# A change to a kernel

A Trainium2 kernel in Tile for eight cores. Each change is traced through the code before it is run; then its result is given, and at the end why.

## The reference

~~~python
import numpy as np
import jax
import jax.numpy as jnp
def _softmax(x, axis=-1):
    return jax.nn.softmax(x, axis=axis)
def _gelu(x):
    return jax.nn.gelu(x, approximate=True)
def _silu(x):
    return jax.nn.silu(x)
def _sigmoid(x):
    return jax.nn.sigmoid(x)
def _layernorm(x, axis=-1, eps=1e-05):
    m = jnp.mean(x, axis=axis, keepdims=True)
    v = jnp.var(x, axis=axis, keepdims=True)
    return (x - m) / jnp.sqrt(v + eps)
def _scatter_add(tgt, idx, src, axis=0):
    return tgt.at[idx].add(src)
def _segment_sum(src, seg, n):
    return jax.ops.segment_sum(src, seg, n)
kernel_name = 'mk_flamingo_gated_d1_seqx_r8_f744bf'
def setup_float32(seed: int=0):
    np.random.seed(seed)
    _w = jnp.asarray
    def _rec_inputs():
        import jax
        import jax.numpy as jnp
        _rk = jax.random.key(0)
        x = 7.22e-05 + 1 * jax.random.normal(jax.random.fold_in(_rk, 1), (32, 128, 128), jnp.float32)
        _lenS = 128 - jax.random.randint(jax.random.fold_in(_rk, 7), (32,), 0, max(1, 128 // 4) + 1, jnp.int32)
        _lenS2 = 128 - jax.random.randint(jax.random.fold_in(_rk, 8), (32,), 0, max(1, 128 // 4) + 1, jnp.int32)
        _ctx_1024P = jax.random.normal(jax.random.fold_in(_rk, 11), (32, 16, 128), jnp.float32)
        _ctx_1024c = jax.random.dirichlet(jax.random.fold_in(_rk, 511), 0.3 * jnp.ones((16,), jnp.float32), (32, 128))
        _ctx_1024t = jnp.einsum('bsk,bkd->bsd', _ctx_1024c, _ctx_1024P)
        _ctx_1024t = _ctx_1024t * jax.lax.rsqrt(jnp.mean(jnp.square(_ctx_1024t)) + 1e-12) * 0.953939
        ctx_1024 = 4.13588e-05 + 0.999923 * (_ctx_1024t + 0.3 * jax.random.normal(jax.random.fold_in(_rk, 611), (32, 128, 128), jnp.float32))
        _g = jax.random.normal(jax.random.fold_in(_rk, 9001), (2, 1), jnp.float32)
        _g = jnp.sign(_g) * jnp.maximum(jnp.abs(_g), 1.0) + (_g == 0) * 1.0
        g_xattn = _g[0]
        g_ffn = _g[1]
        return (x, ctx_1024, g_xattn, g_ffn)
    x, ctx_1024, g_xattn, g_ffn = _rec_inputs()
    def _L0_xattn_setup():
        import jax, jax.numpy as jnp
        import numpy as np
        D_MODEL = 128
        H = 16
        D_K = D_MODEL // H
        key = jax.random.key(0)
        ks = jax.random.split(key, 8)
        B, S = (4, 256)
        q = jax.random.normal(ks[0], (B, S, D_MODEL), dtype=jnp.float32)
        k = jax.random.normal(ks[1], (B, S, D_MODEL), dtype=jnp.float32)
        v = jax.random.normal(ks[2], (B, S, D_MODEL), dtype=jnp.float32)
        scale = 1.0 / np.sqrt(D_MODEL)
        W_q = jax.random.normal(ks[3], (H, D_MODEL, D_K), dtype=jnp.float32) * scale
        W_k = jax.random.normal(ks[4], (H, D_MODEL, D_K), dtype=jnp.float32) * scale
        W_v = jax.random.normal(ks[5], (H, D_MODEL, D_K), dtype=jnp.float32) * scale
        W_o = jax.random.normal(ks[6], (D_MODEL, H * D_K), dtype=jnp.float32) * scale
        b_o = jax.random.normal(ks[7], (D_MODEL,), dtype=jnp.float32) * 0.01
        return {'q': q, 'k': k, 'v': v, 'W_q': W_q, 'W_k': W_k, 'W_v': W_v, 'W_o': W_o, 'b_o': b_o}
    _L0_xattn_all = _L0_xattn_setup()
    _L0_xattn_in = {k: v for k, v in _L0_xattn_all.items() if k in ('W_q', 'W_k', 'W_v', 'W_o', 'b_o')}
    del _L0_xattn_all
    def _L0_ffn_setup():
        import jax, jax.numpy as jnp
        import numpy as np
        EMB = 128
        FF = 4 * EMB
        def _ternary(w):
            scale = jnp.maximum(jnp.mean(jnp.abs(w)), 1e-08)
            w_t = jnp.clip(jnp.round(w / scale), -1.0, 1.0)
            return w + jax.lax.stop_gradient(w_t - w)
        key = jax.random.key(0)
        kx, k1, k2, kb1, kb2 = jax.random.split(key, 5)
        x = jax.random.normal(kx, (4, 256, EMB), dtype=jnp.float32)
        lim1 = 1.0 / np.sqrt(EMB)
        lim2 = 1.0 / np.sqrt(FF)
        W1 = jax.random.uniform(k1, (FF, EMB), jnp.float32, -lim1, lim1)
        b1 = jax.random.uniform(kb1, (FF,), jnp.float32, -lim1, lim1)
        W2 = jax.random.uniform(k2, (EMB, FF), jnp.float32, -lim2, lim2)
        b2 = jax.random.uniform(kb2, (EMB,), jnp.float32, -lim2, lim2)
        return {'x': x, 'W1': W1, 'b1': b1, 'W2': W2, 'b2': b2}
    _L0_ffn_all = _L0_ffn_setup()
    _L0_ffn_in = {k: v for k, v in _L0_ffn_all.items() if k in ('W1', 'b1', 'W2', 'b2')}
    del _L0_ffn_all
    return {'x': x, 'ctx_1024': ctx_1024, 'g_xattn': g_xattn, 'g_ffn': g_ffn, 'L0_xattn_W_q': _L0_xattn_in['W_q'], 'L0_xattn_W_k': _L0_xattn_in['W_k'], 'L0_xattn_W_v': _L0_xattn_in['W_v'], 'L0_xattn_W_o': _L0_xattn_in['W_o'], 'L0_xattn_b_o': _L0_xattn_in['b_o'], 'L0_ffn_W1': _L0_ffn_in['W1'], 'L0_ffn_b1': _L0_ffn_in['b1'], 'L0_ffn_W2': _L0_ffn_in['W2'], 'L0_ffn_b2': _L0_ffn_in['b2']}
def reference_float32(x, ctx_1024, g_xattn, g_ffn, L0_xattn_W_q, L0_xattn_W_k, L0_xattn_W_v, L0_xattn_W_o, L0_xattn_b_o, L0_ffn_W1, L0_ffn_b1, L0_ffn_W2, L0_ffn_b2):
    import jax
    import jax.numpy as jnp
    def _L0_xattn_ref(q, k, v, W_q, W_k, W_v, W_o, b_o):
        import jax, jax.numpy as jnp
        import numpy as np
        D_MODEL = 128
        H = 16
        D_K = D_MODEL // H
        qh = jnp.einsum('bsd,hdk->hbsk', q, W_q)
        kh = jnp.einsum('bsd,hdk->hbsk', k, W_k)
        vh = jnp.einsum('bsd,hdk->hbsk', v, W_v)
        scores = jnp.einsum('hbsk,hbtk->hbst', qh, kh) / jnp.sqrt(jnp.asarray(D_K, qh.dtype))
        attn = jax.nn.softmax(scores, axis=-1)
        out = jnp.einsum('hbst,hbtk->hbsk', attn, vh)
        out = jnp.transpose(out, (1, 2, 0, 3)).reshape(q.shape[0], q.shape[1], H * D_K)
        return out @ W_o.T + b_o
    def _L0_ffn_ref(x, W1, b1, W2, b2):
        import jax, jax.numpy as jnp
        import numpy as np
        EMB = 128
        FF = 4 * EMB
        def _ternary(w):
            scale = jnp.maximum(jnp.mean(jnp.abs(w)), 1e-08)
            w_t = jnp.clip(jnp.round(w / scale), -1.0, 1.0)
            return w + jax.lax.stop_gradient(w_t - w)
        h = jnp.einsum('bsd,fd->bsf', x, _ternary(W1)) + b1
        h = jax.nn.gelu(h, approximate=False)
        out = jnp.einsum('bsf,df->bsd', h, _ternary(W2)) + b2
        return out
    x = x + jnp.tanh(g_xattn[0]) * _L0_xattn_ref(_layernorm(x, axis=-1), ctx_1024, ctx_1024, L0_xattn_W_q, L0_xattn_W_k, L0_xattn_W_v, L0_xattn_W_o, L0_xattn_b_o)
    x = x + jnp.tanh(g_ffn[0]) * _L0_ffn_ref(_layernorm(x, axis=-1), L0_ffn_W1, L0_ffn_b1, L0_ffn_W2, L0_ffn_b2)
    return x
_drawn_inputs = setup_float32
def setup_float32(seed=0):
    import zlib
    import numpy as np
    out = dict(_drawn_inputs(seed))
    spreads = {}
    factors = {'L0_xattn_b_o': 7.742, 'L0_ffn_b1': 8.0, 'L0_ffn_b2': 200.0}
    for name, (base, spread) in spreads.items():
        noise = np.random.default_rng([zlib.crc32(name.encode()), seed]).standard_normal(out[name].shape)
        drawn = base * np.exp(spread * noise) if base else spread * noise
        out[name] = jnp.asarray(drawn.astype(out[name].dtype))
    for name, factor in factors.items():
        out[name] = (out[name] * factor).astype(out[name].dtype)
    return out
def setup_inputs():
    return {k: jnp.asarray(v).astype(jnp.bfloat16) for k, v in setup_float32(0).items()}
def reference(**inputs):
    out = reference_float32(**{k: v.astype(jnp.float32) for k, v in inputs.items()})
    return jax.tree.map(lambda v: v.astype(jnp.bfloat16), out)
~~~

## The kernel

This version passes the check below.

~~~python
import contextlib
import concourse.bass as bass
import concourse.tile as tile
from concourse import mybir
from concourse.libnrt import get_dma_mask_from_physical, logical_to_physical_core_id
BF16 = mybir.dt.bfloat16
F32 = mybir.dt.float32
ACT = mybir.ActivationFunctionType
ALU = mybir.AluOpType
AX = mybir.AxisListType
NB = 4
S = 128
D = 128
H = 16
DK = 8
EPS = 1e-5
SCALE = 1.0 / 8.0**0.5
ORDER = """
    mf nident bn0 m4 sel4 aggr0 eps0 ctr rstd0 wtr ccopy qapply0 bn1 1 qtr0 wcopy bn2 aggr1 aggr2
    wsum0 eps1 3 kmm0 bn3 kmm1 rstd1 qcopy0 aggr3 vmm kcopy0 eps2 qmm0 qmm0b tanh qapply1 rstd2
    qmaska qmask0 qmaskb vcopy wsum1 qapply3 14 scores0 kcopy1 qtr1 wthrmm1 exp0 qapply2 qcopy1
    wthr1 qmm1 scores1 bog qmask1 w2negb obase0 qtr2 exp1 pv0 qcopy2 scores2 w2posb qmm2 wotr exp2
    scores3 woprep qmask2 w2nega pv1 exp3 recip0 scores4 w2posa norm0 qmask3 pv2 exp4 pv3 scores5
    recip1 norm1 otr0 wthrmm0 exp5 ocopy0 scores6 wthr0 w1pos omm0 otr1 pv4 w1neg keep0 pv5 exp6
    ocopy1 scores7 lbn0 recip2 laggr0 norm2 obase1 leps0 omm1 exp7 otr2 pv6 lrstd0 ocopy2 obase2
    recip3a omm2 norm3a lbn2 table pv7 lbn1 wback0 laggr2 recip3b leps2 norm3 lrstd2 laggr1 obase3
    leps1 lapply0 otr3 wback1 wout0 lrstd1 lapply2 ltr0 ocopy3 fb0 lapply1 wout1 ltr2 omm3 lcopy0
    fb1 lbn3 keep1 f10 keep2 lcopy2 laggr3 ltr1 keep3 fb2 leps3 gelu0 lcopy1 fb3 lrstd3 f11 f20
    lapply3 gelu1 f12 fin0 ltr3 gelu2 lcopy3 f21 f13 fin1 f22 gelu3 fin2 f23 fin3
"""
def input_shard_spec():
    eight = ("core_a", "core_b", "hbm")
    return {"x": (eight, None, None), "ctx_1024": (eight, None, None)}
def kernel(tc: tile.TileContext, ins: dict, outs: list) -> None:
    nc = tc.nc
    x, ctx = ins["x"], ins["ctx_1024"]
    out = outs[0]
    Pool = mybir.EngineType.Pool
    SP = mybir.EngineType.SP
    PE, DVE, ACTE = mybir.EngineType.PE, mybir.EngineType.DVE, mybir.EngineType.Activation
    with (
        tc.sbuf_pool(name="const", bufs=1) as const,
        tc.sbuf_pool(name="work", bufs=2) as work,
        tc.psum_pool(name="ps_m", bufs=2) as ps_m,
        tc.psum_pool(name="ps_1", bufs=1) as ps_1,
        contextlib.ExitStack() as stack,
        tc.manual_schedule(engines={PE, DVE, ACTE, Pool, SP}),
    ):
        pools = {"s": stack.enter_context(tc.psum_pool(name="ps_s", bufs=2))}
        ps_s = pools["s"]
        def late_bank(shape, name):
            if "t" not in pools:
                stack.close()
                pools["t"] = stack.enter_context(tc.psum_pool(name="ps_t", bufs=4))
            return pools["t"].tile(shape, F32, name=name, tag="t")
        def bank(shape, dt, name):
            return ps_m.tile(shape, dt, name=name, tag="m")
        xr = const.tile([S, NB, D], BF16, name="xr")
        cr = const.tile([128, 4, D], BF16, name="cr")
        wqkv = const.tile([128, D * DK], BF16, name="wqkv")
        w3 = [ins[f"L0_xattn_W_{n}"].rearrange("h d k -> h (d k)") for n in "qkv"]
        gt = const.tile([128, 2], BF16, name="gt")
        w1n = const.tile([128, 4, D], BF16, name="w1n")
        w2n = const.tile([128, 512], BF16, name="w2n")
        won = const.tile([128, 128], BF16, name="won")
        bo = const.tile([1, 128], BF16, name="bo")
        bias = const.tile([128, 3, 128], BF16, name="bias")
        ones = const.tile([128, 128], BF16, name="ones")
        nc.vector.memset(ones[:], 1.0)
        warm = const.tile([128, 1], F32, name="warm")
        nc.vector.memset(warm[:], 0.0)
        nc.scalar.activation(warm[:], warm[:], ACT.Exp)
        nhalf = const.tile([128, NB], F32, name="nhalf")
        nc.vector.memset(nhalf[:], -0.5)
        onesf = const.tile([128, 128], F32, name="onesf")
        nc.vector.memset(onesf[:], 1.0)
        nc.vector.memset(wqkv[32:64, :], 0.0)
        nc.vector.memset(wqkv[64:128, :], 0.0)
        nc.vector.memset(bias[:], 0.0)
        nc.gpsimd.dma_start(out=cr[:], in_=ctx.rearrange("b (q i) d -> (b q) i d", i=4))
        nc.sync.dma_start(out=xr[:, 0, :], in_=x[0])
        nc.sync.dma_start(out=wqkv[0:16, :], in_=w3[0])
        nc.sync.dma_start(out=wqkv[16:32, :], in_=w3[1])
        nc.sync.dma_start(out=wqkv[32:48, :], in_=w3[2])
        nc.sync.dma_start(out=xr[:, 1:NB, :], in_=x[1:NB].rearrange("b s d -> s b d"))
        nc.sync.dma_start(out=w1n[:], in_=ins["L0_ffn_W1"].rearrange("(c p) d -> p c d", p=128))
        nc.sync.dma_start(out=w2n[:], in_=ins["L0_ffn_W2"][:, :])
        nc.sync.dma_start(out=won[:], in_=ins["L0_xattn_W_o"][:, :])
        nc.sync.dma_start(out=gt[:, 0:1], in_=ins["g_xattn"][:].partition_broadcast(128))
        nc.sync.dma_start(out=gt[:, 1:2], in_=ins["g_ffn"][:].partition_broadcast(128))
        nc.sync.dma_start(out=bo[:], in_=ins["L0_xattn_b_o"][:].unsqueeze(0))
        nc.sync.dma_start(out=bias[0:4, 0, :], in_=ins["L0_ffn_b1"][:].rearrange("(c p) -> c p", c=4))
        nc.sync.dma_start(out=bias[0:1, 1, :], in_=ins["L0_ffn_b2"][:].unsqueeze(0))
        ident = const.tile([128, 128], BF16, name="ident")
        nc.gpsimd.affine_select(
            out=ident[:], in_=ones[:], compare_op=ALU.is_equal, fill=0.0,
            base=0, pattern=[[-1, 128]], channel_multiplier=1,
        )
        mk = const.tile([128, 4, 4], BF16, name="mk")
        nc.gpsimd.affine_select(
            out=mk[:], in_=ones[:, 0:16].rearrange("p (j g) -> p j g", j=4), compare_op=ALU.is_ge, fill=0.0,
            base=0, pattern=[[-8, 4], [-32, 4]], channel_multiplier=1,
        )
        nc.gpsimd.affine_select(
            out=mk[:], in_=mk[:], compare_op=ALU.is_ge, fill=0.0,
            base=7, pattern=[[8, 4], [32, 4]], channel_multiplier=-1,
        )
        mf = const.tile([128, 4], F32, name="mf")
        m4 = const.tile([128, 4, S], BF16, name="m4")
        sel4 = const.tile([128, 4, 128], BF16, name="sel4")
        vau = const.tile([128, NB, H, DK + 1], BF16, name="vau")
        spare = ps_s.tile([128, 2, 512], F32, name="spare", tag="s")
        def spin(n):
            for _ in range(n):
                nc.tensor.matmul(spare[:, 0, 0:128], ones[:], ones[:], start=True, stop=True)
        st1 = const.tile([128, NB, 6], F32, name="st1")
        mv1 = const.tile([128, NB, 2], F32, name="mv1")
        rs1 = const.tile([128, NB], F32, name="rs1")
        xn = const.tile([128, NB, D], BF16, name="xn")
        qbd = [const.tile([128, 4, S], BF16, name=f"qbd{b}") for b in range(NB)]
        def bn(st, src, b):
            nc.vector.bn_stats(st[:, b, :], src[:, b, :])
        def aggr(st, mv, b):
            nc.vector.bn_aggr(mv[:, b, :], st[:, b, :])
        def eps(mv, lo, hi):
            nc.vector.tensor_scalar(out=mv[:, lo:hi, 1], in0=mv[:, lo:hi, 1], scalar1=EPS, scalar2=None, op0=ALU.add)
        def rstd(rs, mv, lo, hi):
            nc.gpsimd.tensor_tensor(out=rs[:, lo:hi], in0=mv[:, lo:hi, 1], in1=nhalf[:, lo:hi], op=ALU.pow)
        def ln_apply(dst, src, b, mv, rs, eng=None):
            (eng or nc.vector).tensor_scalar(
                out=dst, in0=src, scalar1=mv[:, b, 0:1], scalar2=rs[:, b : b + 1],
                op0=ALU.subtract, op1=ALU.mult,
            )
        def tr(src, name):
            p = bank([128, 128], BF16, name)
            nc.tensor.transpose(p[:], src, ident[:])
            return p
        pairs = {0: (0,), 1: (1,), 2: (2, 3)}
        xnT = [const.tile([128, len(p), S], BF16, name=f"xnT{b}") for b, p in pairs.items()]
        qs = {}
        def q_apply(b, eng=None):
            ln_apply(xn[:, b, :], xr[:, b, :], b, mv1, rs1, eng)
        def q_tr(b):
            qs[b] = bank([128, len(pairs[b]), S], BF16, "pxt")
            for i, bb in enumerate(pairs[b]):
                nc.tensor.transpose(qs[b][:, i, :], xn[:, bb, :], ident[:])
        def q_copy(b):
            nc.vector.tensor_copy(xnT[b][:], qs[b][:])
        def q_mm(b):
            qs[b] = bank([128, len(pairs[b]), S], F32, "pq")
            nc.tensor.matmul(qs[b][:], wt[0], xnT[b][:], start=True, stop=True)
        def q_mask(b, lo=0, hi=4):
            q, i = (qs[2], b - 2) if b > 1 else (qs[b], 0)
            nc.vector.tensor_tensor(
                out=qbd[b][:, lo:hi], in0=q[:, i].unsqueeze(1).to_broadcast([128, hi - lo, S]), in1=m4[:, lo:hi],
                op=ALU.mult,
            )
        wt3 = const.tile([128, 3, H, DK], BF16, name="wt3")
        wt = [wt3[:, i].rearrange("d h k -> d (h k)") for i in range(3)]
        def chunk_mask():
            nc.vector.tensor_copy(m4[:], mf[:].unsqueeze(2).to_broadcast([128, 4, S]))
        pT = const.tile([128, NB, H, S], BF16, name="pT")
        x1 = const.tile([128, NB, D], F32, name="x1")
        rec = const.tile([128, NB, H], F32, name="rec")
        units = {}
        def scores(u):
            b, gg = divmod(u, 2)
            ps = ps_s.tile([128, 2, 4, S], F32, name="ps", tag="s")
            units[u] = ps
            if u:
                nc.tensor.matmul(ps[:, 0, 0:2], ones[:], m4[:, 0:2], start=True, stop=True)
            for i in range(2):
                g = 2 * gg + i
                nc.tensor.matmul(
                    ps[:, i], kT[32 * g : 32 * g + 32, b, :], qbd[b][32 * g : 32 * g + 32, :, :], start=True, stop=True
                )
        def expu(u):
            b, gg = divmod(u, 2)
            nc.scalar.activation(
                pT[:, b, 8 * gg : 8 * gg + 8, :], units.pop(u)[:].rearrange("t i j s -> t (i j) s"), ACT.Exp, scale=SCALE
            )
        def pv_unit(u):
            b, gg = divmod(u, 2)
            for h in range(8 * gg, 8 * gg + 8):
                nc.tensor.matmul(po[:, b % 2, h, :], pT[:, b, h, :], vau[:, b, h, :], start=True, stop=True)
        os_ = [const.tile([128, H, DK], BF16, name=f"o{b}") for b in range(NB)]
        def recip(b, lo=0, hi=H):
            nc.vector.reciprocal(rec[:, b, lo:hi], po[:, b % 2, lo:hi, DK])
        def norm(b, lo=0, hi=H):
            nc.vector.tensor_tensor(
                out=os_[b][:, lo:hi, :], in0=po[:, b % 2, lo:hi, 0:DK],
                in1=rec[:, b, lo:hi].unsqueeze(2).to_broadcast([128, hi - lo, DK]), op=ALU.mult,
            )
        oT = [const.tile([128, 128], BF16, name=f"oT{b}") for b in range(NB)]
        ot = {}
        def o_base(b):
            nc.tensor.matmul(x1p[b], ident[:], xr[:, b, :], start=True, stop=False)
            nc.tensor.matmul(x1p[b], ones[:], bias[:, 2, :], start=False, stop=False)
        def o_tr(b):
            ot[b] = tr(os_[b][:].rearrange("s h k -> s (h k)"), "pot")
        def o_copy(b):
            nc.vector.tensor_copy(oT[b][:], ot[b][:])
        def o_mm(b):
            nc.tensor.matmul(x1p[b], oT[b][:], woT[:], start=False, stop=True)
        st2 = const.tile([128, NB, 6], F32, name="st2")
        mv2 = const.tile([128, NB, 2], F32, name="mv2")
        rs2 = const.tile([128, NB], F32, name="rs2")
        mine = [const.tile([128, D], BF16, name=f"mine{b}") for b in range(NB)]
        xT2 = [const.tile([128, S], BF16, name=f"xT2{b}") for b in range(NB)]
        hid = {}
        xn2 = [const.tile([128, D], BF16, name=f"xn2{b}") for b in range(NB)]
        f1t = {}
        def l_apply(b):
            ln_apply(xn2[b][:], x1p[b], b, mv2, rs2)
        def l_tr(b):
            f1t[b] = tr(xn2[b][:], "pxt2")
        def l_copy(b):
            nc.vector.tensor_copy(xT2[b][:], f1t[b][:])
        def keep(b):
            nc.scalar.copy(x1[:, b, :], x1p[b])
        def fb(b):
            hid[b] = late_bank([128, 4, S], "ph")[:]
            nc.tensor.matmul(hid[b], bias[:, 0, :], sel4[:], start=True, stop=False)
        def f1(b):
            for c in range(4):
                nc.tensor.matmul(hid[b][:, c, :], w1T[:, c, :], xT2[b][:], start=False, stop=c == 3)
        def gelu(b):
            hT = const.tile([128, 4, S], BF16, name=f"hT{b}")
            nc.scalar.activation(hT[:], hid[b], ACT.Gelu)
            hid[b] = hT
        def f2(b):
            pf = bank([128, D], F32, "pf")
            nc.tensor.matmul(pf[:], ones[:], bias[:, 1, :], start=True, stop=False)
            for c in range(4):
                nc.tensor.matmul(pf[:], hid[b][:, c, :], w2T[:, c, :], start=False, stop=c == 3)
            hid[b] = pf
        def fin(b):
            nc.vector.scalar_tensor_tensor(
                out=mine[b][:], in0=hid[b][:], scalar=tg[:, 1:2], in1=x1[:, b, :], op0=ALU.mult, op1=ALU.add
            )
        wn = [w1n[:].rearrange("p c d -> p (c d)"), w2n[:]]
        rsum = const.tile([128, 2], F32, name="rsum")
        wabs = const.tile([128, 512], BF16, name="wabs")
        th = const.tile([128, 2], F32, name="th")
        nth = const.tile([128, 2], F32, name="nth")
        wT = [const.tile([128, 4, 128], BF16, name=f"wT{i}") for i in range(2)]
        w1T, w2T = wT
        pos = [const.tile([128, 512], BF16, name=f"pos{i}") for i in range(2)]
        neg = [const.tile([128, 512], BF16, name=f"neg{i}") for i in range(2)]
        nident = const.tile([128, 128], BF16, name="nident")
        def w_sum(i):
            nc.scalar.activation(wabs[:], wn[i], ACT.Abs, accum_out=rsum[:, i : i + 1])
        def w_thr_mm(i):
            qs["t"] = bank([128, 1], F32, "pth")
            nc.tensor.matmul(qs["t"][:], onesf[:], rsum[:, i : i + 1], start=True, stop=True)
        def w_thr(i):
            c = slice(i, i + 1)
            nc.vector.tensor_scalar(
                out=th[:, c], in0=qs["t"][:], scalar1=0.5 / 65536.0, scalar2=0.5e-8, op0=ALU.mult, op1=ALU.max
            )
            nc.vector.tensor_scalar(out=nth[:, c], in0=th[:, c], scalar1=-1.0, scalar2=None, op0=ALU.mult)
        def w_pos(i, eng, lo=0, hi=512):
            eng.tensor_scalar(out=pos[i][:, lo:hi], in0=wn[i][:, lo:hi], scalar1=th[:, i : i + 1], scalar2=None, op0=ALU.is_gt)
        def w_neg(i, eng, lo=0, hi=512):
            eng.tensor_scalar(out=neg[i][:, lo:hi], in0=wn[i][:, lo:hi], scalar1=nth[:, i : i + 1], scalar2=None, op0=ALU.is_lt)
        tg = const.tile([128, 2], F32, name="tg")
        woT = const.tile([128, 128], BF16, name="woT")
        def wo_tr():
            qs["o"] = tr(won[:], "pwo")
        def wo_prep():
            nc.vector.tensor_scalar(out=woT[:], in0=qs["o"][:], scalar1=tg[:, 0:1], scalar2=None, op0=ALU.mult)
        def bog():
            nc.vector.tensor_scalar(out=bias[0:1, 2, :], in0=bo[:], scalar1=tg[0:1, 0:1], scalar2=None, op0=ALU.mult)
        V, G = nc.vector, nc.gpsimd
        cxT = const.tile([128, NB, 4, 32], BF16, name="cxT")
        cxf = cxT[:].rearrange("d b i q -> d (b i q)")
        kT = const.tile([128, NB, S], BF16, name="kT")
        pbank = ps_1.tile([128, 512], F32, name="po", tag="po")
        po = pbank[:, 0 : 2 * H * (DK + 1)].rearrange("p (a h k) -> p a h k", a=2, h=H)
        xbank = ps_1.tile([128, NB, D], F32, name="x1p", tag="x1")
        x1p = [xbank[:, 0], xbank[:, 1], xbank[:, 2], pbank[:, 320:448]]
        hold = {}
        def bn2(b):
            nc.vector.bn_stats(st2[:, b, :], x1p[b])
        def wtr():
            hold["wt"] = pbank[:, 0:192].bitcast(BF16).rearrange("p (k w) -> p k w", w=48)
            v = wqkv[:].rearrange("w (d k) -> w k d", k=DK)
            for k in range(DK):
                nc.tensor.transpose(hold["wt"][:, k, :], v[:, k, :], ident[:, 0:48])
        def wcopy():
            nc.scalar.copy(wt3[:], hold.pop("wt").rearrange("d k (w h) -> d w h k", w=3))
        def ctr():
            hold["c"] = xbank[:].rearrange("p b d -> p (b d)")[:, 0:256].bitcast(BF16).rearrange("p (i c) -> p i c", i=4)
            for i in range(4):
                nc.tensor.transpose(hold["c"][:, i, :], cr[:, i, :], ident[:])
        def ccopy():
            nc.scalar.copy(cxT[:], hold.pop("c").rearrange("d i (b q) -> d b i q", q=32))
        def kmm(part):
            if part == 0:
                nc.tensor.matmul(xbank[:, 0], wt[1], cxf[:, 0:S], start=True, stop=True)
            else:
                hold["k"] = ps_s.tile([128, NB - 1, S], F32, name="pk", tag="s")
                nc.tensor.matmul(hold["k"][:], wt[1], cxf[:, S:], start=True, stop=True)
        def kcopy(part):
            if part == 0:
                nc.scalar.copy(kT[:, 0], xbank[:, 0])
            else:
                nc.vector.tensor_copy(kT[:, 1:NB], hold["k"][:])
        def qmm0b():
            nc.tensor.matmul(pbank[:, 320:448], wt[0], xnT[0][:, 0], start=True, stop=True)
        def qmask0b(j):
            nc.scalar.mul(qbd[0][:, j, :], pbank[:, 320:448], mf[:, j : j + 1])
        def vmm():
            hold["v"] = bank([128, NB, H, DK], F32, "pv")
            for b in range(NB):
                nc.tensor.matmul(
                    hold["v"][:, b].rearrange("t h k -> t (h k)"), cxf[:, S * b : S * b + S], wt[2], start=True, stop=True
                )
        def vcopy():
            nc.vector.tensor_copy(vau[:, :, :, 0:DK], hold["v"][:])
        def do_sel4():
            nc.gpsimd.affine_select(
                out=sel4[:], in_=ones[:].unsqueeze(1).to_broadcast([128, 4, 128]), compare_op=ALU.is_equal, fill=0.0,
                base=0, pattern=[[-1, 4], [0, 128]], channel_multiplier=1,
            )
        def w_back(i):
            hold["w", i] = late_bank([128, 4, 128], "pwt")
            for c in range(4):
                cs = slice(c * 128, c * 128 + 128)
                nc.tensor.matmul(hold["w", i][:, c, :], pos[i][:, cs], ident[:], start=True, stop=False)
                nc.tensor.matmul(hold["w", i][:, c, :], neg[i][:, cs], nident[:], start=False, stop=True)
        steps = {
            "mf": lambda: nc.vector.tensor_reduce(mf[:], mk[:], AX.X, ALU.add),
            "m4": chunk_mask,
            "ctr": ctr, "ccopy": ccopy, "vmm": vmm, "vcopy": vcopy, "sel4": do_sel4, "bog": bog,
            "nident": lambda: nc.gpsimd.tensor_scalar(out=nident[:], in0=ident[:], scalar1=-1.0, scalar2=None, op0=ALU.mult),
            "tanh": lambda: nc.scalar.activation(tg[:], gt[:], ACT.Tanh),
            "wotr": wo_tr, "woprep": wo_prep,
            "w1pos": lambda: w_pos(0, V), "w1neg": lambda: w_neg(0, V),
            "w2posa": lambda: w_pos(1, G, 0, 256), "w2posb": lambda: w_pos(1, G, 256, 512),
            "w2nega": lambda: w_neg(1, G, 0, 256), "w2negb": lambda: w_neg(1, G, 256, 512),
            "recip3a": lambda: recip(3, 0, 8), "norm3a": lambda: norm(3, 0, 8),
            "recip3b": lambda: recip(3, 8, H),
            "table": lambda: nc.scalar.activation(warm[:], warm[:], ACT.Gelu),
            "qmaska": lambda: qmask0b(2), "qmaskb": lambda: qmask0b(3), "qmm0b": qmm0b, "wtr": wtr, "wcopy": wcopy,
        }
        for i in range(2):
            steps |= {
                f"kmm{i}": lambda i=i: kmm(i), f"kcopy{i}": lambda i=i: kcopy(i),
                f"wsum{i}": lambda i=i: w_sum(i), f"wthrmm{i}": lambda i=i: w_thr_mm(i), f"wthr{i}": lambda i=i: w_thr(i),
                f"wback{i}": lambda i=i: w_back(i),
                f"wout{i}": lambda i=i: nc.scalar.copy(wT[i][:], hold["w", i][:]),
            }
        for lo, hi in ((0, 1), (1, 2), (2, 4)):
            steps[f"eps{lo}"] = lambda lo=lo, hi=hi: eps(mv1, lo, hi)
            steps[f"rstd{lo}"] = lambda lo=lo, hi=hi: rstd(rs1, mv1, lo, hi)
        for b in range(NB):
            steps |= {
                f"bn{b}": lambda b=b: bn(st1, xr, b), f"aggr{b}": lambda b=b: aggr(st1, mv1, b),
                f"qapply{b}": lambda b=b: q_apply(b, V if b < 2 else G),
                f"qtr{b}": lambda b=b: q_tr(b), f"qcopy{b}": lambda b=b: q_copy(b), f"qmm{b}": lambda b=b: q_mm(b),
                f"qmask{b}": lambda b=b: q_mask(b, 0, 2 if b == 0 else 4),
                f"recip{b}": lambda b=b: recip(b), f"norm{b}": lambda b=b: norm(b, 8 if b == 3 else 0, H),
                f"otr{b}": lambda b=b: o_tr(b), f"ocopy{b}": lambda b=b: o_copy(b),
                f"obase{b}": lambda b=b: o_base(b), f"omm{b}": lambda b=b: o_mm(b),
                f"lbn{b}": lambda b=b: bn2(b), f"laggr{b}": lambda b=b: aggr(st2, mv2, b),
                f"leps{b}": lambda b=b: eps(mv2, b, b + 1), f"lrstd{b}": lambda b=b: rstd(rs2, mv2, b, b + 1),
                f"lapply{b}": lambda b=b: l_apply(b), f"ltr{b}": lambda b=b: l_tr(b), f"lcopy{b}": lambda b=b: l_copy(b),
                f"keep{b}": lambda b=b: keep(b), f"fb{b}": lambda b=b: fb(b), f"f1{b}": lambda b=b: f1(b),
                f"gelu{b}": lambda b=b: gelu(b), f"f2{b}": lambda b=b: f2(b), f"fin{b}": lambda b=b: fin(b),
            }
        for u in range(2 * NB):
            steps |= {
                f"scores{u}": lambda u=u: scores(u), f"exp{u}": lambda u=u: expu(u), f"pv{u}": lambda u=u: pv_unit(u),
            }
        nc.gpsimd.memset(vau[:, :, :, DK : DK + 1], 1.0)
        spin(20)
        for name in ORDER.split():
            if name.isdigit():
                spin(int(name))
            else:
                steps[name]()
        gat = [nc.dram_tensor(f"gat{b}", [8, S, D], BF16) for b in range(NB)]
        ov = out.rearrange("(r b) s d -> b r (s d)", b=NB)
        with tc.collective(
            replica_groups=[list(range(8))], shared_outs=[e[:] for e in gat], sems=NB
        ) as cc:
            for arm in tc.SwitchCoreId([Pool, SP], n=128):
                phys = int(arm) % 128
                rank = arm.logical % 8
                base = arm.logical - rank
                p_of = [logical_to_physical_core_id(base + r, arm.node_id_4) for r in range(8)]
                if rank == 0:
                    cc.wait_entry_barrier(synchronizes=[gat[NB - 1][:]])
                    for b in range(NB):
                        nc.sync.dma_start(out=out[b], in_=mine[b][:])
                        cc.wait_inc(
                            cc.sems[b],
                            sum(get_dma_mask_from_physical(p_of[r], phys).bit_count() for r in range(1, 8)),
                            acquire=[gat[b][:]],
                        )
                        nc.sync.dma_start(out=ov[b, 1:8], in_=gat[b][1:8].rearrange("r s d -> r (s d)"))
                else:
                    for b in range(NB):
                        cc.remote_dma(
                            gat[b][rank], mine[b][:], remote_sem=cc.sems[b],
                            pid=p_of[0] % 8, routing_id=arm.pa.rid,
                            dma_engine_mask=get_dma_mask_from_physical(phys, p_of[0]),
                        )
~~~

## The check

Each version is built for the chip and then run in the instruction-level simulator with its race detector on. The run must end, and the outputs must be finite and agree with the reference within bounds. A version can fail by a data race, a semaphore race, a deadlock, NaN or inf, wrong values, a read of memory that it has not written, or a refusal by the build. The simulator fills memory that was never written with NaN and refuses most reads of bytes that still belong to an earlier tile. Tile gives a tile its slot at its first write; tiles of one tag take their slots in the order in which the code first writes them, while other ready work may be reordered; a deadlock over slots is found when the kernel is built. The race detector takes semaphore waits and drains, with what follows from them, as order. Queue order serves between TensorE's matmuls and transposes, except in the row-tile case below; on another engine it does not order a compute instruction's write after an earlier compute instruction's read, whatever the distance. It also counts as data races, when nothing orders them, two engines on one PSUM bank and 32-partition quadrant, reads included; two matmuls from different row tiles of one tiling mode into one bank and quadrant; and two Pool instructions in which different Q7 cores both read or both write the same 16 partitions, the cores being counted from each operand's start partition. A wait on an engine's compute instruction covers its earlier compute instructions. Most reads of SBUF or PSUM bytes last written under another tensor's name are refused, padding included.

## Change 1, to the kernel above

~~~diff
--- before.py
+++ after.py
@@ -15,18 +15,19 @@
 DK = 8
 EPS = 1e-5
 SCALE = 1.0 / 8.0**0.5
+WSUM_ACT = (False, True)
 ORDER = """
-    mf nident bn0 m4 sel4 aggr0 eps0 ctr rstd0 wtr ccopy qapply0 bn1 1 qtr0 wcopy bn2 aggr1 aggr2
-    wsum0 eps1 3 kmm0 bn3 kmm1 rstd1 qcopy0 aggr3 vmm kcopy0 eps2 qmm0 qmm0b tanh qapply1 rstd2
-    qmaska qmask0 qmaskb vcopy wsum1 qapply3 14 scores0 kcopy1 qtr1 wthrmm1 exp0 qapply2 qcopy1
-    wthr1 qmm1 scores1 bog qmask1 w2negb obase0 qtr2 exp1 pv0 qcopy2 scores2 w2posb qmm2 wotr exp2
-    scores3 woprep qmask2 w2nega pv1 exp3 recip0 scores4 w2posa norm0 qmask3 pv2 exp4 pv3 scores5
-    recip1 norm1 otr0 wthrmm0 exp5 ocopy0 scores6 wthr0 w1pos omm0 otr1 pv4 w1neg keep0 pv5 exp6
-    ocopy1 scores7 lbn0 recip2 laggr0 norm2 obase1 leps0 omm1 exp7 otr2 pv6 lrstd0 ocopy2 obase2
-    recip3a omm2 norm3a lbn2 table pv7 lbn1 wback0 laggr2 recip3b leps2 norm3 lrstd2 laggr1 obase3
-    leps1 lapply0 otr3 wback1 wout0 lrstd1 lapply2 ltr0 ocopy3 fb0 lapply1 wout1 ltr2 omm3 lcopy0
-    fb1 lbn3 keep1 f10 keep2 lcopy2 laggr3 ltr1 keep3 fb2 leps3 gelu0 lcopy1 fb3 lrstd3 f11 f20
-    lapply3 gelu1 f12 fin0 ltr3 gelu2 lcopy3 f21 f13 fin1 f22 gelu3 fin2 f23 fin3
+    mf bn0 sel4 aggr0 m4 eps0 rstd0 1 wtr qapply0 wcopy bn1 2 qtr0 wotr bn2 qcopy0 1 kmm0 aggr1 bn3
+    qmm0 eps1 qmm0b aggr2 kcopy0 kmm1 qmask0 tanh rstd1 qmaska aggr3 qmaskb woprep eps2 qapply1
+    kcopy1 9 scores0 rstd2 wsum0 qtr1 vmm wsum1 qcopy1 qapply3 vcopy 3 qmm1 scores1 exp0 qout1
+    qapply2 wthrmm0 qmask1 wthrmm1 wthr0 exp1 wthr1 bog pv0 w1neg qtr2 scores2 w1pos w2posb qcopy2
+    w1tern pv1 exp2 qmm2 scores3 recip0 w2nega qout2 norm0 qmask2 otr0 obase0 exp3 pv2 ocopy0 w2negb
+    qmask3 scores4 omm0 obase1 w2ternb exp4 scores5 lbn0 laggr0 leps0 pv3 exp5 lrstd0 scores6 recip1
+    norm1 w2posa lapply0 otr1 pv4 exp6 ocopy1 ltr0 pv5 lcopy0 omm1 scores7 w2terna recip2 lbn1 norm2
+    keep1 laggr1 keep0 otr2 pv6 leps1 exp7 ocopy2 obase2 lrstd1 recip3a omm2 norm3a lbn2 table
+    laggr2 pv7 lapply1 fb0 leps2 recip3b lrstd2 fb1 norm3 fb2 ltr1 lapply2 otr3 obase3 f10 ocopy3
+    lcopy1 keep2 omm3 gelu0 f11 lbn3 ltr2 fb3 laggr3 keep3 lcopy2 f20 gelu1 leps3 lrstd3 f12 fin0
+    f21 gelu2 lapply3 fin1 ltr3 f22 lcopy3 f13 fin2 gelu3 f23 fin3
 """
 def input_shard_spec():
     eight = ("core_a", "core_b", "hbm")
@@ -56,12 +57,12 @@
         def bank(shape, dt, name):
             return ps_m.tile(shape, dt, name=name, tag="m")
         xr = const.tile([S, NB, D], BF16, name="xr")
-        cr = const.tile([128, 4, D], BF16, name="cr")
+        cxf = const.tile([128, NB * S], BF16, name="cxf")
         wqkv = const.tile([128, D * DK], BF16, name="wqkv")
         w3 = [ins[f"L0_xattn_W_{n}"].rearrange("h d k -> h (d k)") for n in "qkv"]
         gt = const.tile([128, 2], BF16, name="gt")
-        w1n = const.tile([128, 4, D], BF16, name="w1n")
-        w2n = const.tile([128, 512], BF16, name="w2n")
+        w1n = const.tile([128, 512], BF16, name="w1n")
+        w2n = const.tile([128, D, 4], BF16, name="w2n")
         won = const.tile([128, 128], BF16, name="won")
         bo = const.tile([1, 128], BF16, name="bo")
         bias = const.tile([128, 3, 128], BF16, name="bias")
@@ -69,6 +70,7 @@
         nc.vector.memset(ones[:], 1.0)
         warm = const.tile([128, 1], F32, name="warm")
         nc.vector.memset(warm[:], 0.0)
+        nc.scalar.dma_start_transpose(out=cxf[:], in_=ctx.rearrange("b t d -> (b t) d"))
         nc.scalar.activation(warm[:], warm[:], ACT.Exp)
         nhalf = const.tile([128, NB], F32, name="nhalf")
         nc.vector.memset(nhalf[:], -0.5)
@@ -77,17 +79,18 @@
         nc.vector.memset(wqkv[32:64, :], 0.0)
         nc.vector.memset(wqkv[64:128, :], 0.0)
         nc.vector.memset(bias[:], 0.0)
-        nc.gpsimd.dma_start(out=cr[:], in_=ctx.rearrange("b (q i) d -> (b q) i d", i=4))
         nc.sync.dma_start(out=xr[:, 0, :], in_=x[0])
         nc.sync.dma_start(out=wqkv[0:16, :], in_=w3[0])
         nc.sync.dma_start(out=wqkv[16:32, :], in_=w3[1])
         nc.sync.dma_start(out=wqkv[32:48, :], in_=w3[2])
         nc.sync.dma_start(out=xr[:, 1:NB, :], in_=x[1:NB].rearrange("b s d -> s b d"))
-        nc.sync.dma_start(out=w1n[:], in_=ins["L0_ffn_W1"].rearrange("(c p) d -> p c d", p=128))
-        nc.sync.dma_start(out=w2n[:], in_=ins["L0_ffn_W2"][:, :])
         nc.sync.dma_start(out=won[:], in_=ins["L0_xattn_W_o"][:, :])
         nc.sync.dma_start(out=gt[:, 0:1], in_=ins["g_xattn"][:].partition_broadcast(128))
         nc.sync.dma_start(out=gt[:, 1:2], in_=ins["g_ffn"][:].partition_broadcast(128))
+        nc.sync.dma_start_transpose(out=w1n[:], in_=ins["L0_ffn_W1"][:, :])
+        nc.sync.dma_start_transpose(
+            out=w2n[:].rearrange("f d c -> f (d c)"), in_=ins["L0_ffn_W2"].rearrange("d (c f) -> (d c) f", c=4)
+        )
         nc.sync.dma_start(out=bo[:], in_=ins["L0_xattn_b_o"][:].unsqueeze(0))
         nc.sync.dma_start(out=bias[0:4, 0, :], in_=ins["L0_ffn_b1"][:].rearrange("(c p) -> c p", c=4))
         nc.sync.dma_start(out=bias[0:1, 1, :], in_=ins["L0_ffn_b2"][:].unsqueeze(0))
@@ -123,7 +126,7 @@
         def aggr(st, mv, b):
             nc.vector.bn_aggr(mv[:, b, :], st[:, b, :])
         def eps(mv, lo, hi):
-            nc.vector.tensor_scalar(out=mv[:, lo:hi, 1], in0=mv[:, lo:hi, 1], scalar1=EPS, scalar2=None, op0=ALU.add)
+            nc.gpsimd.tensor_scalar(out=mv[:, lo:hi, 1], in0=mv[:, lo:hi, 1], scalar1=EPS, scalar2=None, op0=ALU.add)
         def rstd(rs, mv, lo, hi):
             nc.gpsimd.tensor_tensor(out=rs[:, lo:hi], in0=mv[:, lo:hi, 1], in1=nhalf[:, lo:hi], op=ALU.pow)
         def ln_apply(dst, src, b, mv, rs, eng=None):
@@ -149,8 +152,11 @@
         def q_mm(b):
             qs[b] = bank([128, len(pairs[b]), S], F32, "pq")
             nc.tensor.matmul(qs[b][:], wt[0], xnT[b][:], start=True, stop=True)
+        qT = {b: const.tile([128, len(p), S], BF16, name=f"qT{b}") for b, p in pairs.items() if b}
+        def q_out(b):
+            nc.vector.tensor_copy(qT[b][:], qs[b][:])
         def q_mask(b, lo=0, hi=4):
-            q, i = (qs[2], b - 2) if b > 1 else (qs[b], 0)
+            q, i = (qs[0], 0) if b == 0 else (qT[1], 0) if b == 1 else (qT[2], b - 2)
             nc.vector.tensor_tensor(
                 out=qbd[b][:, lo:hi], in0=q[:, i].unsqueeze(1).to_broadcast([128, hi - lo, S]), in1=m4[:, lo:hi],
                 op=ALU.mult,
@@ -168,7 +174,8 @@
             ps = ps_s.tile([128, 2, 4, S], F32, name="ps", tag="s")
             units[u] = ps
             if u:
-                nc.tensor.matmul(ps[:, 0, 0:2], ones[:], m4[:, 0:2], start=True, stop=True)
+                n = 4 if u > 1 else 2
+                nc.tensor.matmul(ps[:, 0, 0:n], ones[:], m4[:, 0:n], start=True, stop=True)
             for i in range(2):
                 g = 2 * gg + i
                 nc.tensor.matmul(
@@ -238,31 +245,38 @@
             nc.vector.scalar_tensor_tensor(
                 out=mine[b][:], in0=hid[b][:], scalar=tg[:, 1:2], in1=x1[:, b, :], op0=ALU.mult, op1=ALU.add
             )
-        wn = [w1n[:].rearrange("p c d -> p (c d)"), w2n[:]]
+        wn = [w1n[:], w2n[:].rearrange("f d c -> f (d c)")]
         rsum = const.tile([128, 2], F32, name="rsum")
         wabs = const.tile([128, 512], BF16, name="wabs")
         th = const.tile([128, 2], F32, name="th")
-        nth = const.tile([128, 2], F32, name="nth")
         wT = [const.tile([128, 4, 128], BF16, name=f"wT{i}") for i in range(2)]
         w1T, w2T = wT
-        pos = [const.tile([128, 512], BF16, name=f"pos{i}") for i in range(2)]
-        neg = [const.tile([128, 512], BF16, name=f"neg{i}") for i in range(2)]
-        nident = const.tile([128, 128], BF16, name="nident")
-        def w_sum(i):
-            nc.scalar.activation(wabs[:], wn[i], ACT.Abs, accum_out=rsum[:, i : i + 1])
+        wsrc = [w1n[:].rearrange("d (c f) -> d c f", c=4), w2n[:].rearrange("f d c -> f c d")]
+        pos = [const.tile([128, 4, 128], BF16, name=f"pos{i}") for i in range(2)]
+        neg = [const.tile([128, 4, 128], BF16, name=f"neg{i}") for i in range(2)]
+        def w_sum(i, act):
+            if act:
+                nc.scalar.activation(wabs[:], wn[i], ACT.Abs, accum_out=rsum[:, i : i + 1])
+            else:
+                nc.vector.tensor_reduce(rsum[:, i : i + 1], wn[i], AX.X, ALU.add, apply_absolute_value=True)
         def w_thr_mm(i):
             qs["t"] = bank([128, 1], F32, "pth")
             nc.tensor.matmul(qs["t"][:], onesf[:], rsum[:, i : i + 1], start=True, stop=True)
         def w_thr(i):
-            c = slice(i, i + 1)
             nc.vector.tensor_scalar(
-                out=th[:, c], in0=qs["t"][:], scalar1=0.5 / 65536.0, scalar2=0.5e-8, op0=ALU.mult, op1=ALU.max
-            )
-            nc.vector.tensor_scalar(out=nth[:, c], in0=th[:, c], scalar1=-1.0, scalar2=None, op0=ALU.mult)
-        def w_pos(i, eng, lo=0, hi=512):
-            eng.tensor_scalar(out=pos[i][:, lo:hi], in0=wn[i][:, lo:hi], scalar1=th[:, i : i + 1], scalar2=None, op0=ALU.is_gt)
-        def w_neg(i, eng, lo=0, hi=512):
-            eng.tensor_scalar(out=neg[i][:, lo:hi], in0=wn[i][:, lo:hi], scalar1=nth[:, i : i + 1], scalar2=None, op0=ALU.is_lt)
+                out=th[:, i : i + 1], in0=qs["t"][:], scalar1=0.5 / 65536.0, scalar2=0.5e-8, op0=ALU.mult, op1=ALU.max
+            )
+        def w_pos(i, eng, lo=0, hi=4):
+            eng.tensor_scalar(
+                out=pos[i][:, lo:hi], in0=wsrc[i][:, lo:hi], scalar1=th[:, i : i + 1], scalar2=None, op0=ALU.is_gt
+            )
+        def w_neg(i, eng, lo=0, hi=4):
+            eng.tensor_scalar(
+                out=neg[i][:, lo:hi], in0=wsrc[i][:, lo:hi], scalar1=nhalf[:, 0:1], scalar2=th[:, i : i + 1],
+                op0=ALU.mult, op1=ALU.is_gt,
+            )
+        def w_tern(i, eng, lo=0, hi=4):
+            eng.tensor_tensor(out=wT[i][:, lo:hi], in0=pos[i][:, lo:hi], in1=neg[i][:, lo:hi], op=ALU.subtract)
         tg = const.tile([128, 2], F32, name="tg")
         woT = const.tile([128, 128], BF16, name="woT")
         def wo_tr():
@@ -270,10 +284,8 @@
         def wo_prep():
             nc.vector.tensor_scalar(out=woT[:], in0=qs["o"][:], scalar1=tg[:, 0:1], scalar2=None, op0=ALU.mult)
         def bog():
-            nc.vector.tensor_scalar(out=bias[0:1, 2, :], in0=bo[:], scalar1=tg[0:1, 0:1], scalar2=None, op0=ALU.mult)
+            nc.gpsimd.tensor_scalar(out=bias[0:1, 2, :], in0=bo[:], scalar1=tg[0:1, 0:1], scalar2=None, op0=ALU.mult)
         V, G = nc.vector, nc.gpsimd
-        cxT = const.tile([128, NB, 4, 32], BF16, name="cxT")
-        cxf = cxT[:].rearrange("d b i q -> d (b i q)")
         kT = const.tile([128, NB, S], BF16, name="kT")
         pbank = ps_1.tile([128, 512], F32, name="po", tag="po")
         po = pbank[:, 0 : 2 * H * (DK + 1)].rearrange("p (a h k) -> p a h k", a=2, h=H)
@@ -289,12 +301,6 @@
                 nc.tensor.transpose(hold["wt"][:, k, :], v[:, k, :], ident[:, 0:48])
         def wcopy():
             nc.scalar.copy(wt3[:], hold.pop("wt").rearrange("d k (w h) -> d w h k", w=3))
-        def ctr():
-            hold["c"] = xbank[:].rearrange("p b d -> p (b d)")[:, 0:256].bitcast(BF16).rearrange("p (i c) -> p i c", i=4)
-            for i in range(4):
-                nc.tensor.transpose(hold["c"][:, i, :], cr[:, i, :], ident[:])
-        def ccopy():
-            nc.scalar.copy(cxT[:], hold.pop("c").rearrange("d i (b q) -> d b i q", q=32))
         def kmm(part):
             if part == 0:
                 nc.tensor.matmul(xbank[:, 0], wt[1], cxf[:, 0:S], start=True, stop=True)
@@ -305,7 +311,7 @@
             if part == 0:
                 nc.scalar.copy(kT[:, 0], xbank[:, 0])
             else:
-                nc.vector.tensor_copy(kT[:, 1:NB], hold["k"][:])
+                nc.scalar.copy(kT[:, 1:NB], hold["k"][:])
         def qmm0b():
             nc.tensor.matmul(pbank[:, 320:448], wt[0], xnT[0][:, 0], start=True, stop=True)
         def qmask0b(j):
@@ -323,22 +329,16 @@
                 out=sel4[:], in_=ones[:].unsqueeze(1).to_broadcast([128, 4, 128]), compare_op=ALU.is_equal, fill=0.0,
                 base=0, pattern=[[-1, 4], [0, 128]], channel_multiplier=1,
             )
-        def w_back(i):
-            hold["w", i] = late_bank([128, 4, 128], "pwt")
-            for c in range(4):
-                cs = slice(c * 128, c * 128 + 128)
-                nc.tensor.matmul(hold["w", i][:, c, :], pos[i][:, cs], ident[:], start=True, stop=False)
-                nc.tensor.matmul(hold["w", i][:, c, :], neg[i][:, cs], nident[:], start=False, stop=True)
         steps = {
             "mf": lambda: nc.vector.tensor_reduce(mf[:], mk[:], AX.X, ALU.add),
             "m4": chunk_mask,
-            "ctr": ctr, "ccopy": ccopy, "vmm": vmm, "vcopy": vcopy, "sel4": do_sel4, "bog": bog,
-            "nident": lambda: nc.gpsimd.tensor_scalar(out=nident[:], in0=ident[:], scalar1=-1.0, scalar2=None, op0=ALU.mult),
+            "vmm": vmm, "vcopy": vcopy, "sel4": do_sel4, "bog": bog,
             "tanh": lambda: nc.scalar.activation(tg[:], gt[:], ACT.Tanh),
             "wotr": wo_tr, "woprep": wo_prep,
-            "w1pos": lambda: w_pos(0, V), "w1neg": lambda: w_neg(0, V),
-            "w2posa": lambda: w_pos(1, G, 0, 256), "w2posb": lambda: w_pos(1, G, 256, 512),
-            "w2nega": lambda: w_neg(1, G, 0, 256), "w2negb": lambda: w_neg(1, G, 256, 512),
+            "w1pos": lambda: w_pos(0, V), "w1neg": lambda: w_neg(0, V), "w1tern": lambda: w_tern(0, V),
+            "w2posa": lambda: w_pos(1, G, 0, 2), "w2posb": lambda: w_pos(1, G, 2, 4),
+            "w2nega": lambda: w_neg(1, G, 0, 2), "w2negb": lambda: w_neg(1, G, 2, 4),
+            "w2terna": lambda: w_tern(1, G, 0, 2), "w2ternb": lambda: w_tern(1, G, 2, 4),
             "recip3a": lambda: recip(3, 0, 8), "norm3a": lambda: norm(3, 0, 8),
             "recip3b": lambda: recip(3, 8, H),
             "table": lambda: nc.scalar.activation(warm[:], warm[:], ACT.Gelu),
@@ -347,9 +347,7 @@
         for i in range(2):
             steps |= {
                 f"kmm{i}": lambda i=i: kmm(i), f"kcopy{i}": lambda i=i: kcopy(i),
-                f"wsum{i}": lambda i=i: w_sum(i), f"wthrmm{i}": lambda i=i: w_thr_mm(i), f"wthr{i}": lambda i=i: w_thr(i),
-                f"wback{i}": lambda i=i: w_back(i),
-                f"wout{i}": lambda i=i: nc.scalar.copy(wT[i][:], hold["w", i][:]),
+                f"wsum{i}": lambda i=i: w_sum(i, WSUM_ACT[i]), f"wthrmm{i}": lambda i=i: w_thr_mm(i), f"wthr{i}": lambda i=i: w_thr(i),
             }
         for lo, hi in ((0, 1), (1, 2), (2, 4)):
             steps[f"eps{lo}"] = lambda lo=lo, hi=hi: eps(mv1, lo, hi)
@@ -359,6 +357,7 @@
                 f"bn{b}": lambda b=b: bn(st1, xr, b), f"aggr{b}": lambda b=b: aggr(st1, mv1, b),
                 f"qapply{b}": lambda b=b: q_apply(b, V if b < 2 else G),
                 f"qtr{b}": lambda b=b: q_tr(b), f"qcopy{b}": lambda b=b: q_copy(b), f"qmm{b}": lambda b=b: q_mm(b),
+                f"qout{b}": lambda b=b: q_out(b),
                 f"qmask{b}": lambda b=b: q_mask(b, 0, 2 if b == 0 else 4),
                 f"recip{b}": lambda b=b: recip(b), f"norm{b}": lambda b=b: norm(b, 8 if b == 3 else 0, H),
                 f"otr{b}": lambda b=b: o_tr(b), f"ocopy{b}": lambda b=b: o_copy(b),
~~~

### Trace

1. Hunks in order.
 - `ORDER` is rewritten. `ctr`, `ccopy`, `nident`, `wback*` and `wout*` go; `qout1`, `qout2`, `w1tern`, `w2terna` and `w2ternb` come. `WSUM_ACT` is added.
 - `cr` becomes `cxf` [128, 512], filled by a transposing DMA from the ACT queue. `w1n` becomes [128, 512] and `w2n` [128, D, 4], filled by transposing DMAs from SP.
 - `eps` and `bog` move to gpsimd.
 - `qT[1]` and `qT[2]` are added (SBUF); `q_mask` reads them for b > 0.
 - The filler matmul in `scores` widens to n = 4 for u > 1 (one 2 KiB bank).
 - The ternary path: `nth` and `nident` go; `pos` and `neg` are [128, 4, 128]; `w_neg` uses `nhalf` and `th`; `w_tern` writes `wT` directly.
 - `kcopy(1)` moves to ACT; `ctr`, `ccopy`, `cxT` and `w_back` are removed.

2. DMA layouts. `ctx.rearrange("b t d -> (b t) d")` is [512, 128], transposed to `cxf` [d, 512], token b*128+t. `cxf[:, 0:S]` is batch 0, `cxf[:, S:]` batches 1 to 3, and `vmm` takes `S*b`. The same token order feeds K and V, so softmax is unaffected. W1 [f, d] becomes `w1n[d, f]`. W2 viewed as (d c) f becomes `w2n[f, d, c]`. dtype is bf16 and the row counts are multiples of 16; the queues are ACT and SP, as the Trainium skill's DMA page asks of a DMA transpose. Do the two streams overlap? That page says two streams in flight corrupt each other; Tile orders transposes on different streams, and also against remote sends. This closes.

3. Chunk indexing of the weights. `wsrc[0]` is d c f, so `w1T[:, c, :]` is [d, f in chunk], what `f1` contracts with `xT2`. `wsrc[1]` is f c d, so `w2T[:, c, :]` is [f, d], what `f2` contracts with `hid`. The layouts agree.

4. gpsimd moves. `eps` reads and writes `mv` in SBUF, and `bog` reads `bo` and `tg` and writes `bias`, all SBUF; no PSUM operand is involved. `eps` then `rstd` touch the same partitions, so each Q7 core reads its own. `bog` follows `tanh`, and `obase0` follows `bog`. Closed.

5. Tag "m", two slots. First writes: pxt0, pwo, pq0, pxt1, pv, pq1, pth0, pth1, pxt2, pq2, pot0. pq0 takes pxt0's slot after `qcopy0`; pxt1 takes pq0's after `qmask0` and pv takes pwo's after `woprep`, both of which stand before `qtr1`; pq1 needs `qcopy1`; pth0 needs `vcopy`; pth1 can take pq1's slot after `qout1`, earlier on DVE. `qmask1` reads `qT[1]`, so it does not hold pq1. pot0 and later tiles have their copies before them. No cycle shows here.

6. Tag "s", two slots. `spare` is first, pk (`kmm1`) second, ps0 third. `kcopy1 9 scores0` leaves pk read before `scores0`, but `spare` is written again by the `3` after `vcopy`. Could `scores0` wait for `spare`, whose last writer is behind it on TensorE? Slots come from a free pool, and pk is released by `kcopy1`, so ps0 takes pk's slot. `scores1` stands after the `3`, so it can take `spare`'s. Under a strictly rotating allocator this would be a build-time cycle; the free pool makes that unlikely. `fb0` comes after `exp7`, so closing `ps_s` is sound, and the late pool now holds only four `ph` tiles.

7. Threshold handoff. `w_thr_mm` does `qs["t"] = bank([128, 1], F32, "pth")`, and `w_thr` reads `in0=qs["t"][:]`. The Python runs in `ORDER`: `wthrmm0 qmask1 wthrmm1 wthr0 exp1 wthr1`. Is one key enough?
 - `wthrmm0`: `qs["t"]` = pth0, holding the sum of |W1|.
 - `wthrmm1`: `qs["t"]` = pth1, holding the sum of |W2|.
 - `wthr0`: reads pth1, so `th[:, 0]` gets W2's threshold.
 - `wthr1`: reads pth1, right for W2.
 The old list had `wthrmm1 ... wthr1` before `wthrmm0 ... wthr0`, one pair at a time. W1 is uniform in ±0.0884 (mean |w| about 0.0442, right threshold 0.0221); W2 in ±0.0442 (mean 0.0221, threshold 0.0110). So `th[:, 0]` is about 0.0110, half of what it should be. pth0 is never read, which refuses nothing. All bytes read are written, so this gives finite wrong numbers.

8. The negative test. `scalar1=nhalf[:, 0:1]`, `scalar2=th`, `op0=ALU.mult, op1=ALU.is_gt` computes -0.5*w > th. `nc.vector.memset(nhalf[:], -0.5)` is unchanged. `th` still uses `0.5 / 65536.0`, that is 0.5*mean. So the test is w < -2*th, that is w < -mean, whereas the reference rounds to -1 at w < -0.5*mean. The positive test is w > th. The old line compared with `nth` = -th. Does anything scale `th` up to compensate? No; `w_pos` uses the same `th`.
 - W2: positives above 0.0110 are right (37.5 %); negatives only below -0.0221 (25 % instead of 37.5 %). So 12.5 % of the entries are 0 where -1 is wanted.
 - W1 with the substituted threshold: negatives below -0.0221 are right by accident; positives above 0.0110 give 43.75 % instead of 37.5 %.

9. Size in the output. A W2 row has 512 entries, of which about 64 are wrong, all with the same sign of error. h has spread near 10, so gelu(h) averages about 4 and the error is around 64*4 = 250 per output, comparable to the FFN sum itself. `fin` multiplies by `tg[:, 1:2]`, and |g| is at least 1, so tanh is at least 0.76. No cancellation or bounds of ordinary size hide this.

10. Remaining places. Both pointer scalars in `w_neg` are F32, one dtype, as the Trainium skill's VectorE page requires; `pos` and `neg` are both written before each `tern` (`w1neg w1pos w1tern`; `w2posb w2negb w2ternb`; `w2nega w2posa w2terna`). `w2terna` precedes `f20`. The widened filler writes [128, 4, 128] fp32, exactly 2 KiB, and is overwritten by the `start=True` score matmul behind it on TensorE. `kcopy1` on ACT reads PSUM legally. `qout2` precedes `qmask2` and `qmask3`. No NaN source appears.

11. Weighing. Two value faults are certain on every schedule: the factor of two in `w_neg`, and `wthr0` reading the second `pth`. They do not cancel, since W2's negatives are wrong whatever happens to W1. The only earlier failure that is possible is a slot cycle on tag "s", which the free pool argues against. The forecast is a run that ends with finite outputs far from the reference.

Verdict before the run: it gives wrong values (chance of passing: 2 in 100).

### Result

The version gave wrong values.

~~~text
AssertionError: relative error 1.930683e+00 > 2e-2
assert 1.9306825619071983 < 0.02
~~~

## Trying a fix

Steps 7 and 8 found the two faults behind relative error 1.930683e+00 against 2e-2: `wthr0` reads the second `pth`, and `nhalf` doubles the negative threshold. A repair needs a separate handle per weight and a factor of -1 in `w_neg`, leaving `nhalf` for `rstd`.

~~~diff
--- before.py
+++ after.py
@@ -75,4 +75,6 @@
         nhalf = const.tile([128, NB], F32, name="nhalf")
         nc.vector.memset(nhalf[:], -0.5)
+        mone = const.tile([128, 1], F32, name="mone")
+        nc.vector.memset(mone[:], -1.0)
         onesf = const.tile([128, 128], F32, name="onesf")
         nc.vector.memset(onesf[:], 1.0)
@@ -261,9 +263,9 @@
                 nc.vector.tensor_reduce(rsum[:, i : i + 1], wn[i], AX.X, ALU.add, apply_absolute_value=True)
         def w_thr_mm(i):
-            qs["t"] = bank([128, 1], F32, "pth")
-            nc.tensor.matmul(qs["t"][:], onesf[:], rsum[:, i : i + 1], start=True, stop=True)
+            qs["t", i] = bank([128, 1], F32, "pth")
+            nc.tensor.matmul(qs["t", i][:], onesf[:], rsum[:, i : i + 1], start=True, stop=True)
         def w_thr(i):
             nc.vector.tensor_scalar(
-                out=th[:, i : i + 1], in0=qs["t"][:], scalar1=0.5 / 65536.0, scalar2=0.5e-8, op0=ALU.mult, op1=ALU.max
+                out=th[:, i : i + 1], in0=qs["t", i][:], scalar1=0.5 / 65536.0, scalar2=0.5e-8, op0=ALU.mult, op1=ALU.max
             )
         def w_pos(i, eng, lo=0, hi=4):
@@ -273,5 +275,5 @@
         def w_neg(i, eng, lo=0, hi=4):
             eng.tensor_scalar(
-                out=neg[i][:, lo:hi], in0=wsrc[i][:, lo:hi], scalar1=nhalf[:, 0:1], scalar2=th[:, i : i + 1],
+                out=neg[i][:, lo:hi], in0=wsrc[i][:, lo:hi], scalar1=mone[:, 0:1], scalar2=th[:, i : i + 1],
                 op0=ALU.mult, op1=ALU.is_gt,
             )
~~~

Each `wthr` now reads the sum its own `wthrmm` wrote, and -w > th is exactly w < -th. The two `pth` tiles are live together in the two slots of tag "m"; `vcopy` and `qout1` free those slots first, and `pxt2` follows both reads, so no cycle arises. `mone` adds 32 bytes per partition and keeps both pointer scalars F32. The remaining risk is a value fault that the large error hid, for instance in a transposed layout. Chance of passing: 90 in 100.

The patched version passed the check.

The run confirms that the two mends together remove the wrong values and that no other value fault exceeds the bound; neither was run alone, and the patched version was not run on a chip. The patch cures both faults and keeps the transposing loads and the direct ternary path. It gives up only one small tile and its memset, with `nhalf` left as `rstd` needs it. `qs["o"]` is stored once, and each batch's key in `qs` is read before it is stored again, so no other place needs mending. A separate handle is one repair of the handoff and not the only one: `wthr0` placed before `wthrmm1` in `ORDER` would also make it read its own sum; that was not run.

## Why change 1 failed

Two rules decide the case, and both are arithmetic or Python in the code. A name looked up when a step is traced gives the tile stored last, so Tile orders the read against the wrong producer without complaint. A comparison `k * w > th` with negative k means w < th / k, so only k = -1 mirrors `w_pos`.

Before the change each `wthrmm` was followed by its own `wthr` before the other one ran, and `nth` held -th outright. How much each fault adds to the error was not run separately. A chip executing the failing version would compute the same wrong weights: harm, by the code.

The trace in hindsight. The forecast of the trace was right, and steps 7 and 8 decided it; the patched version mends exactly the lines they name.

Step 6 rests on slots being taken from a free pool: `pk` is released by `kcopy1`, so `ps0` need not wait for `spare`, which the `3` after `vcopy` writes again. Both versions were built and ran to the comparison, so no slot cycle arises.

Step 9 is a rough estimate, not run. Its "64" holds: 12.5 % of 512. Steps 2 and 3 closed the layouts, and the passing run bears them out. That the two transposing streams are not in flight together rests on Tile's ordering of them, as step 2 says; the agreement of the values does not test it.

To carry over. When a reordered step list separates a producer from its consumer, check that any Python dictionary key between them is not reassigned in between; and when a negated threshold is folded into a multiply, redo the inequality with the constant actually stored.
